# A change to a kernel

A Trainium2 kernel in Tile for eight cores. Each change is traced through the code before it is run; then its result is given, and at the end why.

## The inputs

From the reference program:

~~~python
kernel_name = 'mk_seq_postln_d2_jaxref_r8_84590e'
~~~

The reference program's inputs, by name, type and shape, before any split over the cores:

~~~text
L0_attn_x: bfloat16 [4, 1024, 128]
L0_attn_wq: bfloat16 [128, 1024]
L0_attn_wk_down: bfloat16 [128, 64]
L0_attn_wv_down: bfloat16 [128, 64]
L0_attn_wk_up: bfloat16 [32, 128]
L0_attn_wv_up: bfloat16 [32, 128]
L0_attn_wo: bfloat16 [1024, 128]
L0_ffn_rhs: bfloat16 [128, 128]
L1_attn_W_KQV: bfloat16 [384, 128]
L1_attn_W_O: bfloat16 [128, 128]
L1_ffn_W1: bfloat16 [512, 128]
L1_ffn_b1: bfloat16 [512]
L1_ffn_W2: bfloat16 [128, 512]
L1_ffn_b2: bfloat16 [128]
~~~

## The kernel

This version passes the check below. Parts that the changes do not touch are left out, as marked.

~~~python
import numpy as np
import concourse.bass as bass
import concourse.tile as tile
from concourse import mybir
from concourse.libnrt import (
    TRN2_NUM_CORES_PER_NODE,
    PhysicalAddress,
    get_dma_mask_from_physical,
    logical_to_physical_core_id,
)
BF = mybir.dt.bfloat16
F32 = mybir.dt.float32
ACTF = mybir.ActivationFunctionType
ALU = mybir.AluOpType
AX = mybir.AxisListType
ENG = mybir.EngineType
NODE = TRN2_NUM_CORES_PER_NODE
EPS = 1e-5
FC = 1
MAGIC = 12582912.0
GROUPS = [list(range(8))]
def input_shard_spec():
    return {}
def _phys_of(node_parity):
    return [logical_to_physical_core_id(lg, node_parity, trn_type="TRN2") for lg in range(NODE)]
def _bits(mask):
    return [e for e in range(16) if mask >> e & 1]
def _tables():
    import ml_dtypes
    bf = ml_dtypes.bfloat16
    r = np.arange(64)
    own = (r[:, None] <= r[None, :]).astype(np.float32)
    strict = (r[:, None] < r[None, :]).astype(np.float32)
    mask = np.zeros((2, 128, 128), np.float32)
    mask[0] = np.concatenate([np.tile(own, (1, 2)), np.tile(strict, (1, 2))], axis=0)
    mask[1] = np.concatenate([np.tile(own, (1, 2)), np.tile(own, (1, 2))], axis=0)
    inv = 1.0 / 10000.0 ** (np.arange(0, 8, 2, dtype=np.float32) / 8.0)
    pos = np.arange(1024, dtype=np.float32)
    fr = inv[:, None] * pos[None, :]
    fr = np.repeat(fr, 2, axis=0)
    fr = np.tile(fr, (16, 1))
    fr = fr.reshape(128, 4, 128, 2).transpose(3, 0, 1, 2)
    cs = np.stack([np.cos(fr), np.sin(fr)], axis=2)
    qsel = np.zeros((128, 4), np.float32)
    for p in range(128):
        qsel[p, (p // 8) % 4] = 1.0
    bsel = np.repeat(np.eye(4, dtype=np.float32)[:, :, None], 128, axis=2).astype(bf)
    return bsel, np.where(mask > 0, 0.0, -1e38).astype(bf), cs.astype(bf), qsel.astype(bf)
PE_WARM, PE_WARM_AT = 0.62, 12500
LAT = {
    ("PE", "DVE"): 200, ("PE", "ACT"): 200, ("PE", "POOL"): 200, ("DVE", "PE"): 178, ("ACT", "PE"): 176, ("POOL", "PE"): 170,
    ("ACT", "DVE"): 155, ("DVE", "ACT"): 170, ("DVE", "DVE"): 127, ("POOL", "DVE"): 75, ("DVE", "POOL"): 155,
    ("POOL", "POOL"): 100, ("PE", "PE"): 0, ("ACT", "ACT"): 0, ("POOL", "ACT"): 100, ("ACT", "POOL"): 155,
}
class Op:
    def __init__(self, eng, dur, fn, deps, acq, rel, ready, bias):
        self.eng, self.dur, self.fn, self.acq, self.rel, self.ready, self.bias = eng, dur, fn, acq, rel, ready, bias
        self.alts, self.cold = None, False
        if isinstance(eng, dict):
            self.alts, self.eng = eng, next(iter(eng))
            self.dur = eng[self.eng]
        self.deps = [d if isinstance(d, tuple) else (d, None) for d in deps if d is not None]
        self.users = []
        self.rank = None
class Hold:
    def __init__(self, kind):
        self.kinds = (kind,) if isinstance(kind, str) else kind
        self.kind, self.slot, self.left = None, None, 0
class Planner:
    def __init__(self, slots):
        self.ops = []
        self.bias, self.cold = 0, False
        self.slots = {k: list(range(n)) for k, n in slots.items()}
    def op(self, eng, dur, fn, *deps, acq=None, rel=None, ready=0):
        o = Op(eng, dur, fn, deps, acq, rel, ready, self.bias)
        o.cold = self.cold
        if rel is not None:
            rel.left += 1
        for d, _ in o.deps:
            d.users.append(o)
        self.ops.append(o)
        return o
    def lat(self, d, o, extra):
        return LAT[(d.eng, o.eng)] if extra is None else extra
    def pick(self, hold):
        for n, k in enumerate(hold.kinds):
            if len(self.slots[k]) > n:
                return k
        return None
    def run(self):
        for o in reversed(self.ops):
            best = 0
            for u in o.users:
                for d, e in u.deps:
                    if d is o:
                        best = max(best, u.rank + self.lat(o, u, e))
            o.rank = best + (int(o.dur * PE_WARM) if o.eng == "PE" and not o.cold else o.dur)
        free = {}
        waiting = {}
        for eng in ("PE", "DVE", "POOL", "ACT"):
            waiting[eng] = [o for o in self.ops if eng == o.eng or (o.alts and eng in o.alts)]
            free[eng] = 0
        for o in self.ops:
            o.end = None
        t, left = 0, len(self.ops)
        releases = []
        while left:
            progressed = False
            nxt = []
            for r in list(releases):
                if r[0] <= t:
                    r[1].left -= 1
                    if r[1].left == 0:
                        self.slots[r[1].kind].append(r[1].slot)
                        self.slots[r[1].kind].sort()
                    releases.remove(r)
                else:
                    nxt.append(r[0])
            for eng, lst in waiting.items():
                if free[eng] > t:
                    nxt.append(free[eng])
                    continue
                cand = []
                for o in lst:
                    if any(d.end is None for d, _ in o.deps):
                        continue
                    rt = max([o.ready] + [d.end + self.lat(d, o, e) for d, e in o.deps])
                    if rt > t:
                        nxt.append(rt)
                        continue
# ... lines 131 to 133 left out
                if cand:
                    o = max(cand, key=lambda c: c.rank + c.bias)
                    for l in waiting.values():
                        if o in l:
# ... lines 138 to 155 left out
            if not progressed:
                t = min(n for n in nxt if n > t)
def kernel(tc: tile.TileContext, ins: dict, outs: list) -> None:
    nc = tc.nc
# ... lines 160 to 167 left out
    def pool(**kw):
        g = tc.tile_pool(**kw)
        pools.append(g)
        return g.__enter__()
    K = pool(name="konst", bufs=1)
    W = pool(name="work", bufs=4)
    PP = pool(name="probs", bufs=6)
    PS = pool(name="psum", bufs=1, space=bass.MemoryType.PSUM)
    s_tiles = [PS.tile([128, 2, 512], F32, tag=f"S{i}", name=f"S{i}") for i in range(3)]
    acc_t = PS.tile([128, 512], F32, tag="acc", name="acc")
    mt_t = PS.tile([128, 512], F32, tag="mt", name="mt")
    V, A, G, T = nc.vector, nc.scalar, nc.gpsimd, nc.tensor
    def as_bf(ap):
        return ap.bitcast(BF)
    def acopy(dst, src):
        A.activation(dst, src, ACTF.Copy)
    def mm(o, l, r, start=True, stop=True, skip=False):
        T.matmul(o, lhsT=l, rhs=r, start=start, stop=stop, skip_group_check=skip)
    pid_s = nc.sync.partition_id()
    par_s, bat_s = pid_s % 2, pid_s // 2
    x = ins["L0_attn_x"]
    xk = K.tile([128, 8, 128], BF, name="xk")
    xv = x.rearrange("b (kb r two) d -> b two r kb d", two=2, r=64)
    ident = K.tile([128, 128], BF, name="ident")
    wq = K.tile([128, 1024], BF, name="wq")
    wku = K.tile([32, 128], BF, name="wku")
    wvu = K.tile([32, 128], BF, name="wvu")
    wkd = K.tile([128, 64], BF, name="wkd")
    wvd = K.tile([128, 64], BF, name="wvd")
    xres = K.tile([128, 4, 128], BF, name="xres")
    wo = K.tile([128, 8, 128], BF, name="wo")
    rhs = K.tile([128, 128], BF, name="rhs")
    wkqv = K.tile([128, 3, 128], BF, name="wkqv")
    wo1 = K.tile([128, 128], BF, name="wo1")
    w1 = K.tile([128, 4, 128], BF, name="w1")
    w2 = K.tile([128, 512], BF, name="w2")
    b1r = K.tile([4, 128], BF, name="b1r")
    bsel = K.tile([4, 4, 128], BF, name="bsel")
    b1T = K.tile([128, 4], F32, name="b1T")
    b2 = K.tile([1, 128], BF, name="b2")
    maskt = K.tile([128, 128], BF, name="maskt")
    csT = K.tile([128, 2, 2, 4, 128], BF, name="csT")
    qself = K.tile([128, 4], BF, name="qself")
    warm = K.tile([1, 2], F32, name="warm")
# ... lines 212 to 219 left out
    nc.sync.dma_start(out=xk[64:128, 2:8], in_=xv[bass.ds(bat_s, 1), bass.ds(1 - par_s, 1), :, 2:8, :])
    G.memset(ident[:], 1.0)
    G.affine_select(
        out=ident[:], in_=ident[:], pattern=[[1, 128]], compare_op=ALU.is_equal, fill=0.0, base=0, channel_multiplier=-1
    )
    G.dma_start(out=wku[:], in_=ins["L0_attn_wk_up"][:, :])
# ... lines 226 to 234 left out
    for half, dyn in ((0, par_s), (1, 1 - par_s)):
        nc.sync.dma_start(out=csT[:, half], in_=t_cs[bass.ds(dyn, 1), :, :, :, :])
    nc.sync.dma_start(out=w1[:], in_=ins["L1_ffn_W1"].rearrange("(b f) e -> f b e", b=4))
    nc.sync.dma_start(out=w2[:], in_=ins["L1_ffn_W2"][:, :])
    nc.sync.dma_start(out=b1r[:], in_=ins["L1_ffn_b1"].rearrange("(b f) -> b f", b=4))
    nc.sync.dma_start(out=bsel[:], in_=t_bsel[:, :, :])
    nc.sync.dma_start(out=b2[:], in_=ins["L1_ffn_b2"].unsqueeze(0))
    pd = [K.tile([128, 2, 2, 256], BF, name=f"pd{i}") for i in range(4)]
    v0 = K.tile([128, 8, 2, 33], BF, name="v0")
    v1 = K.tile([128, 8, 16, 9], BF, name="v1")
    neghalf = K.tile([128, 1], F32, name="neghalf")
    ones_f = K.tile([128, 128], F32, name="ones_f")
    ones_b = K.tile([1, 128], BF, name="ones_b")
    ones_c = K.tile([128, 1], BF, name="ones_c")
    x2T = K.tile([128, 4, 2, 128], BF, name="x2T")
    every = [K.tile([128, 8, 128 if c != FC else 130], BF, name=f"every{c}") for c in range(4)]
    recs = K.tile([128, 96], F32, name="recs")
    safe = K.tile([128, 2, 96], F32, name="safe")
    flagf = K.tile([1, 1], F32, name="flagf")
    flag = K.tile([1, 1], mybir.dt.int32, name="flag")
# ... lines 255 to 258 left out
    G.memset(ones_f[:], 1.0)
    G.memset(ones_b[:], 1.0)
    G.memset(ones_c[:], 1.0)
    G.memset(v1[:, :, :, 8:9], 1.0)
    for t in every:
        V.memset(t[:], 0.0)
    P = Planner({"S": 3, "mt": 1})
    op = P.op
    def copy_op(n, dst, src, *deps, alts=("DVE", "ACT"), **kw):
        durs = {"DVE": 65 + n, "ACT": 52 + 0.833 * n}
        def f(eng):
            (V.tensor_copy if eng == "DVE" else acopy)(dst() if callable(dst) else dst, src())
        return op({e: int(durs[e]) for e in alts}, 0, f, *deps, **kw)
    def M():
        h = P.current
        return mt_t if h is None or h.kind == "mt" else s_tiles[h.slot][:, 0, :]
    def S(h):
        return s_tiles[h.slot]
    xT = K.tile([128, 8, 2, 64], BF, name="xT")
    wkuT = K.tile([128, 32], BF, name="wkuT")
    wqT = [K.tile([128, 4, 128], BF, name=f"wqT{i}") for i in range(2)]
    wqk = K.tile([128, 4, 2, 2, 32], BF, name="wqk")
    wkd4 = K.tile([128, 2, 2, 32], BF, name="wkd4")
# ... lines 282 to 285 left out
    def f():
        for h in range(8):
            T.transpose(as_bf((acc_t if h < 4 else S(hq)[:, 0, :])[:, 64 * (h % 4) : 64 * (h % 4) + 64]), wq[:, h * 128 : (h + 1) * 128], ident[:])
    o_wqT = op("PE", 856, f, acq=hq, ready=3150)
    hk = Hold("mt")
    o_kuT = op("PE", 107, lambda: T.transpose(as_bf(mt_t[:, 0:16]), wku[:], ident[0:32, 0:32]), acq=hk, ready=3300)
    c_kuT = op("DVE", 85, lambda: V.tensor_copy(wkuT[:], as_bf(mt_t[:, 0:16])), o_kuT, rel=hk)
    c_wq0 = op("DVE", 331, lambda: V.tensor_copy(wqT[0][:].rearrange("p a b -> p (a b)"), as_bf(acc_t[:, 0:256])), o_wqT)
    c_wq1 = op("ACT", 478, lambda: acopy(wqT[1][:].rearrange("p a b -> p (a b)"), as_bf(S(hq)[:, 0, 0:256])), o_wqT, rel=hq)
    hx0 = Hold("S")
    def f():
        for i in range(2):
            T.transpose(as_bf(S(hx0)[:, 0, 64 * i : 64 * i + 64]), xk[:, i, :], ident[:])
    o_x0 = op("PE", 214, f, acq=hx0, ready=4650)
    c_x0 = op("DVE", 198, lambda: V.tensor_copy(xT[:, 0:2].rearrange("p a h r -> p (a h r)"), as_bf(S(hx0)[:, 0, 0:128])), o_x0, rel=hx0)
    hqk = Hold("S")
    def f():
        for h in range(8):
            for i in range(2):
                mm((acc_t if i == 0 else S(hqk)[:, 0, :])[:, 32 * h : 32 * h + 32], wqT[h // 4][:, h % 4, :], wkuT[:])
    o_qk = op("PE", 432, f, c_wq0, c_wq1, c_kuT, acq=hqk)
    def qk_src(i):
        return (acc_t if i == 0 else S(hqk)[:, 0, :])[:, 0:256].rearrange("p (g j l) -> p j g l", g=2, l=32)
# ... lines 309 to 311 left out
    def f():
        for i in range(6):
            T.transpose(as_bf(S(hx1)[:, 0, 64 * i : 64 * i + 64]), xk[:, 2 + i, :], ident[:])
    o_x1 = op("PE", 642, f, acq=hx1, ready=6200)
    c_x1 = [
# ... lines 317 to 322 left out
    k0 = K.tile([128, 2, 1024], BF, name="k0")
    V.memset(k0[:], 0.0)
    q0 = K.tile([128, 4, 4, 128], BF, name="q0")
# ... lines 326 to 329 left out
        def b1_():
            return mt_t if c == 0 else S(h1)[:, 0, :]
        def f():
            t = b1_()
            mm(t[:, 0:256], wkd4[:].rearrange("p g u l -> p (g u l)"), xT[:, 2 * c : 2 * c + 2].rearrange("p a h r -> p (a h r)"))
            for i in range(2):
                mm(t[:, 256 + 64 * i : 320 + 64 * i], xT[:, 2 * c + i].rearrange("p h r -> p (h r)"), wvd[:])
# ... lines 337 to 356 left out
        def q_bank(j2):
            return acc_t if c == 0 and j2 == 0 else S(h2)[:, j2, :]
        def f():
            for j in range(4):
                mm(
                    q_bank(j // 2)[:, 128 * (j % 2) : 128 * (j % 2) + 128],
                    wqk[:, j].rearrange("p g u l -> p (g u l)"),
                    xT[:, 2 * c : 2 * c + 2, 0, :],
                )
# ... lines 366 to 380 left out
    wvo = K.tile([128, 2, 128], BF, name="wvo")
    rhsq = K.tile([128, 128], BF, name="rhsq")
    rsc_b = K.tile([128, 128], F32, name="rsc_b")
    wvuT = K.tile([128, 32], BF, name="wvuT")
    rT = K.tile([128, 128], BF, name="rT")
    def vop(dur, fn, *deps, **kw):
        return op("DVE", dur, fn, *deps, **kw)
    def quantize_ops(src, dep, n, wd):
        am = W.tile([128, 1], F32, tag="am" + n, name="am")
        sc = W.tile([128, 1], F32, tag="sc" + n, name="sc")
        ri = W.tile([128, 1], F32, tag="ri" + n, name="ri")
        y = W.tile([128, 128], F32, tag="qy" + n, name="qy")
        q = W.tile([128, 128], BF, tag="qq" + n, name="qq")
# ... lines 394 to 396 left out
        o = vop(196, lambda: V.tensor_scalar(y[:], src, ri[:, 0:1], MAGIC, op0=ALU.mult, op1=ALU.add), o)
        o = vop(135, lambda: V.tensor_scalar(y[:], y[:], MAGIC + 127.0, MAGIC - 127.0, op0=ALU.min, op1=ALU.max), o)
        o = op(
            {"DVE": 135, "POOL": 230}, 0,
# ... lines 401 to 404 left out
    def f():
        T.transpose(as_bf(S(hA)[:, 0, 0:16]), wvu[:], ident[0:32, 0:32])
        T.transpose(as_bf(S(hA)[:, 0, 64:128]), rhs[:], ident[:])
    o = op("PE", 134, f, acq=hA, ready=5400)
    c_vu = copy_op(32, wvuT[:], lambda: as_bf(S(hA)[:, 0, 0:16]), o, rel=hA)
    c_rT = copy_op(128, rT[:], lambda: as_bf(S(hA)[:, 0, 64:128]), o, rel=hA)
    o_rq, o_rsc, rsc, rq = quantize_ops(rT[:], c_rT, "r", 0)
    dg = K.tile([128, 128], F32, name="dg")
    o_dg = op("POOL", 400, lambda: G.tensor_scalar(dg[:], ident[:], rsc[:, 0:1], None, op0=ALU.mult), o_rsc)
    hB = Hold("S")
    def f():
        for g in range(2):
            for h in range(4):
                mm(S(hB)[32 * h : 32 * h + 32, 0, 128 * g : 128 * g + 128], wvuT[:], wo[:, 4 * g + h, :], skip=True)
    o = op("PE", 323, f, c_vu, acq=hB, ready=8000)
    c_wvo = copy_op(256, wvo[:].rearrange("p g d -> p (g d)"), lambda: S(hB)[:, 0, 0:256], o, rel=hB)
    hC = Hold("S")
    def f():
        T.transpose(as_bf(S(hC)[:, 0, 0:64]), rq[:], ident[:])
        mm(S(hC)[:, 0, 128:256], ones_f[:], dg[:])
    o = op("PE", 533, f, o_rq, o_dg, acq=hC)
    c_rq = copy_op(128, rhsq[:], lambda: as_bf(S(hC)[:, 0, 0:64]), o, rel=hC)
    c_rsc = copy_op(128, rsc_b[:], lambda: S(hC)[:, 0, 128:256], o, rel=hC)
    qsel_b = K.tile([128, 4, 128], BF, name="qsel_b")
    o_qs = op(
        "POOL", 900, lambda: G.tensor_copy(qsel_b[:], qself[:].unsqueeze(2).to_broadcast([128, 4, 128])), ready=9000
    )
    wT1 = K.tile([128, 5, 128], BF, name="wT1")
    wo1T = K.tile([128, 128], BF, name="wo1T")
    hD = Hold("S")
    def f():
        for i in range(4):
            T.transpose(as_bf(S(hD)[:, 0, 64 * i : 64 * i + 64]), wkqv[:, i, :] if i < 3 else wo1[:], ident[:])
    o = op("PE", 428, f, acq=hD, ready=9000)
    c_wT = copy_op(
        384, wT1[:, 0:5:2, :], lambda: as_bf(S(hD)[:, 0, 0:192]).rearrange("p (a b) -> p a b", b=128), o, rel=hD
    )
    c_wo1 = copy_op(128, wo1T[:], lambda: as_bf(S(hD)[:, 0, 192:256]), o, rel=hD)
    c_rot = None
    for i in range(2):
        d2 = wT1[:, 2 * i + 1, :].rearrange("p (a two) -> p a two", two=2)
        s2 = wT1[:, 2 * i, :].rearrange("p (a two) -> p a two", two=2)
        o = op("POOL", 332, lambda d2=d2, s2=s2: G.tensor_scalar(d2[:, :, 0], s2[:, :, 1], -1.0, None, op0=ALU.mult), c_wT)
        c_rot = op("POOL", 176, lambda d2=d2, s2=s2: G.tensor_copy(d2[:, :, 1], s2[:, :, 0]), (o, 0), (c_rot, 0) if c_rot else None)
    w1T = K.tile([128, 4, 128], BF, name="w1T")
    w2T = K.tile([128, 4, 128], BF, name="w2T")
    c_ffw = {}
    def ternary(key, src, dst, rdy):
        n = key
        rs = K.tile([128, 1], F32, name="rs" + n)
        th = K.tile([128, 3], F32, name="th" + n)
        lo = K.tile([128, 512], BF, name="lo" + n)
        hi = K.tile([128, 512], BF, name="hi" + n)
        wt = K.tile([128, 512], BF, name="wt" + n)
        o = vop(602, lambda: V.tensor_reduce(rs[:], src, axis=AX.X, op=ALU.add, apply_absolute_value=True), ready=rdy)
        h = Hold(("mt", "S"))
        o = op("PE", 60, lambda: mm(M()[:, 0:1], ones_f[:], rs[:]), o, acq=h)
        o = vop(69, lambda: V.tensor_scalar(th[:, 0:1], M()[:, 0:1], 1.0 / 65536.0, 1e-8, op0=ALU.mult, op1=ALU.max), o, rel=h)
        o1 = vop(69, lambda: V.tensor_scalar(th[:, 1:2], th[:, 0:1], -0.5, None, op0=ALU.mult), o)
        o2 = vop(69, lambda: V.tensor_scalar(th[:, 2:3], th[:, 0:1], 0.5, None, op0=ALU.mult), o)
        o1 = vop(263, lambda: V.tensor_scalar(lo[:], src, th[:, 1:2], None, op0=ALU.is_lt), o1)
        o2 = vop(263, lambda: V.tensor_scalar(hi[:], src, th[:, 2:3], None, op0=ALU.is_gt), o2)
        o = vop(335, lambda: V.tensor_tensor(wt[:], hi[:], lo[:], op=ALU.subtract), o1, o2)
        h = Hold(("mt", "S"))
        def f():
            for i in range(4):
                T.transpose(as_bf(M()[:, 64 * i : 64 * i + 64]), wt[:, i * 128 : (i + 1) * 128], ident[:])
        o = op("PE", 428, f, o, acq=h)
        c_ffw[key] = vop(331, lambda: V.tensor_copy(dst[:].rearrange("p a b -> p (a b)"), as_bf(M()[:, 0:256])), o, rel=h)
    P.bias = 10000
    hb1 = Hold(("mt", "S"))
    o = op("PE", 60, lambda: T.transpose(as_bf(M()[:, 0:2]), b1r[:], ident[0:4, 0:4]), acq=hb1, ready=12500)
    c_b1 = op("DVE", 70, lambda: V.tensor_copy(b1T[:], as_bf(M()[:, 0:2])), o, rel=hb1)
    ternary("w1", w1[:].rearrange("p a b -> p (a b)"), w1T, 40000)
    ternary("w2", w2[:], w2T, 40000)
    P.bias = 0
    def layernorm_ops(src, dst, dep, n, psum=False, rel=None):
        st = W.tile([128, 6], F32, tag="st" + n, name="st")
        mv = W.tile([128, 2], F32, tag="mv" + n, name="mv")
        rs = W.tile([128, 1], F32, tag="rs" + n, name="rs")
        o = vop(202, lambda: V.bn_stats(st[:], src()), dep)
        o = vop(75, lambda: V.bn_aggr(mv[:], st[:]), o)
        def f():
            G.tensor_scalar(rs[:], mv[:, 1:2], EPS, None, op0=ALU.add)
            G.tensor_tensor(rs[:], rs[:], neghalf[:], op=ALU.pow)
        o = op("POOL", 790, f, o)
        return vop(
            319 if psum else 196,
            lambda: V.tensor_scalar(dst, src(), mv[:, 0:1], rs[:, 0:1], op0=ALU.subtract, op1=ALU.mult),
            o, rel=rel,
        )
    def copy_through_psum(pe_dur, pe_fn, deps, n, dst, src, bf=True):
        h = Hold(("mt", "S"))
        o = op("PE", pe_dur, pe_fn, *deps, acq=h)
        def f(eng):
            (V.tensor_copy if eng == "DVE" else acopy)(dst, src())
        return op({"DVE": int(65 + n * (0.52 if bf else 1.04)), "ACT": int(52 + 0.833 * n)}, 0, f, o, rel=h)
    def through_psum(pe_dur, pe_fn, deps, dve_dur, dve_fn, ready=0):
        h = Hold(("mt", "S"))
        o = op("PE", pe_dur, pe_fn, *deps, acq=h, ready=ready)
        return vop(dve_dur, dve_fn, o, rel=h)
    k1 = K.tile([128, 4, 8, 2, 64], BF, name="k1")
    o_k1z = [op("POOL", 900, lambda t=t: G.memset(k1[:, t], 0.0)) for t in range(4)]
    q1 = K.tile([128, 4, 4, 128], BF, name="q1")
    x2 = [K.tile([128, 128], BF, name=f"x2_{c}") for c in range(4)]
    x3b = [K.tile([128, 128], BF, name=f"x3b_{c}") for c in range(4)]
    x3T = K.tile([128, 4, 128], BF, name="x3T")
    yo = [K.tile([128, 128 if c != FC else 132], BF, name=f"yo{c}") for c in range(4)]
    K1, Q1, V1, X3T = [None] * 4, [None] * 4, [None] * 4, [None] * 4
    same = _phys_of(0) == _phys_of(1)
    n_arms = NODE if same else 4 * NODE
    def arm_target(arm, r):
        ph = _phys_of(arm.node_id_4 & 1)[arm.logical - arm.logical % 8 + r]
        pa = PhysicalAddress.from_phys(ph)
        return pa, get_dma_mask_from_physical(arm.pa.phys, ph)
    def xchg_x2(c):
        for arm in tc.SwitchCoreId([ENG.Pool], n=n_arms):
            pa, mask = arm_target(arm, (arm.logical % 8) ^ 1)
            eng = _bits(mask)[:16]
            cc.remote_dma(
                x2T[:, c, 1, :], x2T[:, c, 0, :], remote_sem=cc.sems[c], pid=pa.pnc, routing_id=pa.rid,
                dma_engine_mask=sum(1 << e for e in eng),
            )
            cc.wait_inc(cc.sems[c], len(eng), acquire=[x2T[:, c, 1, :]])
    def yo_part(c, parity):
        return yo[c][:] if c != FC else yo[c][:, 2 * parity : 2 * parity + 130]
    def send_out(c):
        for arm in tc.SwitchCoreId([ENG.Pool], n=n_arms):
            rank = arm.logical % 8
            if rank == 0:
                G.tensor_copy(every[c][:, 0, :], yo_part(c, 0))
                if c > 0:
                    cc.wait_inc(cc.sems[3 + c], 28 if c == 1 else 14, acquire=[every[i][:] for i in ((0, 1) if c == 1 else (c,))])
            else:
                pa, mask = arm_target(arm, 0)
                eng = _bits(mask)
                eng = [eng[(2 * rank) % len(eng)], eng[(2 * rank + 1) % len(eng)]]
                cc.remote_dma(
                    every[c][:, rank, :], yo_part(c, rank % 2), remote_sem=cc.sems[4 if c < 2 else 3 + c], pid=pa.pnc,
                    routing_id=pa.rid, dma_engine_mask=sum(1 << e for e in eng), local_sem=cc.sems[7],
                )
                cc.wait_inc(cc.sems[7], 2, acquire_for_writing=[yo[c][:]], block_collective=c == 3)
        if c == 0:
            return
        if c == 1:
            store(0)
        store(c)
    def store(c):
        ov = out.rearrange("b (c r p) d -> c r b (p d)", c=4, p=2)
        ev = every[c][:].rearrange("q (b p) d -> q b (p d)", p=2)
        nc.sync.dma_start(out=ov[c], in_=ev if c != FC else ev[:, :, 2:258], cond=pid_s == 0)
    def tail0_math(on, dep, res, x2_dst):
        onf = on[:].rearrange("p h l -> p (h l)")
        oT = W.tile([128, 2, 128], BF, tag="oT", name="oT")
        r1 = W.tile([128, 128], F32, tag="r1", name="r1")
        x1 = W.tile([128, 128], F32, tag="x1", name="x1")
        qT = W.tile([128, 128], BF, tag="qT", name="qT")
        f0 = W.tile([128, 128], F32, tag="f0", name="f0")
        def f():
            for i in range(2):
                T.transpose(as_bf(M()[:, 64 * i : 64 * i + 64]), onf[:, i * 128 : (i + 1) * 128], ident[:])
        o = copy_through_psum(214, f, [dep], 256, oT[:].rearrange("p a b -> p (a b)"), lambda: as_bf(M()[:, 0:128]))
        def f():
            for i in range(2):
                mm(M()[:, 0:128], oT[:, i, :], wvo[:, i, :], start=i == 0, stop=i == 1)
        o = through_psum(214, f, [o, c_wvo], 202, lambda: V.tensor_tensor(r1[:], M()[:, 0:128], res, op=ALU.add))
        ox1 = layernorm_ops(lambda: r1[:], x1[:], o, "a")
        o, _, sc, q = quantize_ops(x1[:], ox1, "l", 0)
        o = copy_through_psum(
            107, lambda: T.transpose(as_bf(M()[:, 0:64]), q[:], ident[:]), [o], 128, qT[:], lambda: as_bf(M()[:, 0:64])
        )
        o = through_psum(
            107, lambda: mm(M()[:, 0:128], qT[:], rhsq[:]), [o, c_rq],
            263, lambda: V.scalar_tensor_tensor(f0[:], M()[:, 0:128], sc[:, 0:1], rsc_b[:], op0=ALU.mult, op1=ALU.mult),
        )
        o = vop(202, lambda: V.tensor_tensor(f0[:], f0[:], x1[:], op=ALU.add), o, c_rsc)
        return layernorm_ops(lambda: f0[:], x2_dst, o, "b")
    def tail0(c, on, dep):
        o = tail0_math(on, dep, xres[:, c, :], x2[c][:])
        o = copy_through_psum(
            107, lambda: T.transpose(as_bf(M()[:, 0:64]), x2[c][:], ident[:]), [o], 128, x2T[:, c, 0, :], lambda: as_bf(M()[:, 0:64])
        )
        ox = op("POOL", 300, lambda: xchg_x2(c), o)
        qa = W.tile([128, 128], BF, tag="qa", name="qa")
        qb = W.tile([128, 128], BF, tag="qb", name="qb")
        qs_ = W.tile([128, 128], BF, tag="qs", name="qs")
        h = Hold(("mt", "S"))
        def f():
            for i in range(2):
                mm(M()[:, i * 128 : (i + 1) * 128], wT1[:, 2 + i, :], x2T[:, c, 0, :])
        o = op("PE", 214, f, o, c_rot, acq=h)
        oa = vop(202, lambda: V.tensor_tensor(qa[:], M()[:, 0:128], csT[:, 0, 0, c, :], op=ALU.mult), o, rel=h)
        ob = vop(202, lambda: V.tensor_tensor(qb[:], M()[:, 128:256], csT[:, 0, 1, c, :], op=ALU.mult), o, rel=h)
        o = vop(135, lambda: V.tensor_tensor(qs_[:], qa[:], qb[:], op=ALU.add), oa, ob, o_qs)
        Q1[c] = [
            vop(
                335,
                lambda: V.tensor_tensor(
                    q1[:, c],
                    qs_[:].unsqueeze(1).to_broadcast([128, 4, 128]),
                    qsel_b[:],
                    op=ALU.mult,
                ),
                o,
            )
        ]
        ta = W.tile([128, 2, 128], BF, tag="ta", name="ta")
        tb = W.tile([128, 2, 128], BF, tag="tb", name="tb")
        hk = Hold(("mt", "S"))
        def f():
            for i in range(2):
                mm(M()[:, i * 256 : (i + 1) * 256], wT1[:, i, :], x2T[:, c].rearrange("p h r -> p (h r)"))
        o = op("PE", 427, f, (ox, 2000), c_rot, acq=hk)
        oa = vop(335, lambda: V.tensor_tensor(ta[:], M()[:, 0:256].rearrange("p (h r) -> p h r", h=2), csT[:, :, 0, c, :], op=ALU.mult), o, rel=hk)
        ob = vop(335, lambda: V.tensor_tensor(tb[:], M()[:, 256:512].rearrange("p (h r) -> p h r", h=2), csT[:, :, 1, c, :], op=ALU.mult), o, rel=hk)
        K1[c] = [
            op(
                {"DVE": 202, "POOL": 480},
                0,
                lambda eng, t=t: (V if eng == "DVE" else G).tensor_tensor(
                    k1[32 * t : 32 * t + 32, t, 2 * c : 2 * c + 2].rearrange("p k h r -> p h k r"),
                    ta[32 * t : 32 * t + 32].rearrange("p h (k r) -> p h k r", k=2),
                    tb[32 * t : 32 * t + 32].rearrange("p h (k r) -> p h k r", k=2),
                    op=ALU.add,
                ),
                oa, ob, o_k1z[t],
            )
            for t in range(4)
        ]
        def f():
            for i in range(2):
                for h_ in range(2):
                    mm(
                        M()[64 * h_ : 64 * h_ + 64, i * 128 : (i + 1) * 128],
                        x2T[:, c, h_, 64 * i : 64 * i + 64], wT1[:, 4, :], skip=True,
                    )
        V1[c] = copy_through_psum(
            428, f, [(ox, 2000), c_wT], 256, v1[:, 2 * c : 2 * c + 2, :, 0:8],
            lambda: M()[:, 0:256].rearrange("p (a h d) -> p a h d", a=2, h=16), bf=False,
        )
    def tail1a_math(on, dep, x2_, x3b_, x3T_):
        aT = W.tile([128, 128], BF, tag="aT", name="aT")
        r3 = W.tile([128, 128], F32, tag="r3", name="r3")
        o = through_psum(
            107, lambda: T.transpose(as_bf(M()[:, 0:64]), on[:].rearrange("p h d -> p (h d)"), ident[:]), [dep],
            131, lambda: V.tensor_copy(aT[:], as_bf(M()[:, 0:64])),
        )
        o = through_psum(
            107, lambda: mm(M()[:, 0:128], aT[:], wo1T[:]), [o, c_wo1],
            202, lambda: V.tensor_tensor(r3[:], M()[:, 0:128], x2_, op=ALU.add),
        )
        o = layernorm_ops(lambda: r3[:], x3b_, o, "c")
        return through_psum(
            107, lambda: T.transpose(as_bf(M()[:, 0:64]), x3b_, ident[:]), [o],
            131, lambda: V.tensor_copy(x3T_, as_bf(M()[:, 0:64])),
        )
    def tail1a(c, on, dep):
        X3T[c] = tail1a_math(on, dep, x2[c][:], x3b[c][:], x3T[:, c, :])
    def tail1b_math(c, x3t_done, x3b_, x3T_, yo_, last_scores, last_exp):
        g = W.tile([128, 4, 128], BF, tag="g", name="g")
        if c < 3:
            h = Hold("S")
            h_ = lambda: S(h)[:, 0, :]
            t_ = lambda: S(h)[:, 1, 0:128]
            hold1, hold2 = {"acq": h}, {}
        else:
            h = Hold("mt")
            h_ = lambda: acc_t[:, :]
            t_ = lambda: mt_t[:, 0:128]
            hold1, hold2 = {}, {"acq": h}
        if c == 3:
            o0 = op(
                "PE", 427, lambda: mm(h_(), b1r[:], bsel[:].rearrange("p b r -> p (b r)"), stop=False, skip=True),
                state["norm"],
            )
        else:
            o0 = None
        def f():
            for b in range(4):
                mm(h_()[:, 128 * b : 128 * b + 128], w1T[:, b, :], x3T_, start=c < 3, skip=True)
        o1 = op("PE", 428, f, x3t_done, o0, c_ffw["w1"], (last_scores, 0) if last_scores else None, **hold1)
        def f():
            mm(t_(), ident[:], x3b_, stop=False)
            mm(t_(), ones_b[:], b2[:], start=False, stop=False)
        o2 = op("PE", 214, f, o1, **hold2)
        gs = []
        parts = ((0, 1, 2, 3),) if c < 3 else ((0, 1), (2, 3))
        for bs in parts:
            def f(bs=bs):
                if c == 3:
                    A.activation(
                        g[:, bs[0] : bs[-1] + 1, :].rearrange("p b r -> p (b r)"), h_()[:, 128 * bs[0] : 128 * bs[-1] + 128], ACTF.Gelu
                    )
                    return
                for b in bs:
                    A.activation(g[:, b, :], h_()[:, 128 * b : 128 * b + 128], ACTF.Gelu, bias=b1T[:, b : b + 1])
            gs.append(op("ACT", 265 if c == 3 else 1004 + (1283 if c == 0 else 0), f, o1, last_exp, c_b1))
        for bs, o in zip(parts, gs):
            def f(bs=bs):
                for b in bs:
                    mm(t_(), g[:, b, :], w2T[:, b, :], start=False, stop=b == 3)
            o = o2 = op("PE", 107 * len(bs), f, o, (o2, 0), c_ffw["w2"])
        return layernorm_ops(t_, yo_, o, "d", psum=True, rel=h)
    def tail1b(c, last_scores, last_exp):
        return tail1b_math(c, X3T[c], x3b[c][:], x3T[:, c, :], yo[c][:] if c != FC else yo[c][:, 2:130], last_scores, last_exp)
    pd_use, pf_use = [None] * 4, [None] * 6
    counts = {"pd": 0, "pf": 0}
    state = {"sc": None, "exp": None}
    def batch(layer, c, jobs, diag, acc):
        h = Hold("S")
        box = {}
        def f_sc(i):
            s = S(h)
            kT, heads, q, vs = jobs[i][:4]
            if diag:
                sv = s[:, i, 0:384].rearrange("p (u w) -> p u w", u=2)
                mm(sv[:, :, 0:128], ident[:], maskt[:].unsqueeze(1).to_broadcast([128, 2, 128]), stop=False, skip=True)
                for kb, lo, hi, o0, o1 in ((2 * c + 1, 64, 128, 0, 64), (2 * c, 0, 128, 64, 192)):
                    mm(sv[:, :, o0:o1], kT(kb), q[:, :, lo:hi], start=False, stop=kb == 2 * c, skip=True)
            else:
                mm(s[:, i, :].rearrange("p (u w) -> p u w", u=4), kT(jobs[i][4]), q)
        kdeps = [d for ds in (K0 if layer == 0 else K1)[: c + 1] for d in ds]
        qdeps = (Q0 if layer == 0 else Q1)[c]
        vdeps = (V0 if layer == 0 else V1)[: c + 1]
        o_sc = op(
            "PE", 528 if diag else 424, lambda: f_sc(0), *kdeps, *qdeps, (state["sc"], 0) if state["sc"] else None, acq=h
        )
        o_sc = op("PE", 528 if diag else 424, lambda: f_sc(1), (o_sc, 0))
        state["sc"] = o_sc
        scale = 128.0**-0.5 if layer == 0 else 8.0**-0.5
        if diag:
            n = counts["pd"]
            counts["pd"] += 1
            p = pd[n % 4]
            prev = pd_use[n % 4]
            def f_exp():
                A.activation(p[:, :, :, 64:256], S(h)[:, :, 0:384].rearrange("p i (u w) -> p i u w", u=2), ACTF.Exp, scale=scale)
            o_exp = op("ACT", 691, f_exp, o_sc, (state["exp"], 0) if state["exp"] else None, prev, rel=h)
            o_p = o_exp
        else:
            n = counts["pf"]
            counts["pf"] += 1
            p = PP.tile([128, 2, 4, 128], BF, tag="pf", name="pf")
            prev = pf_use[n % 6]
            def f_exp():
                A.activation(p[:].rearrange("p i u w -> p i (u w)"), S(h)[:], ACTF.Exp, scale=scale)
            o_p = o_exp = op("ACT", 904, f_exp, o_sc, (state["exp"], 0) if state["exp"] else None, prev, rel=h)
        state["exp"] = o_exp
        def f_pv():
            todo = []
            for i, job in enumerate(jobs):
                for u, hd in enumerate(job[1]):
                    if diag:
                        todo.append((hd, p[:, i, u, 0:128], job[3](hd, 2 * c + 1)))
                        todo.append((hd, p[:, i, u, 128:256], job[3](hd, 2 * c)))
                    else:
                        todo.append((hd, p[:, i, u, :], job[3](hd, job[4])))
            for n_, (hd, l, r) in enumerate(todo):
                acc["left"] -= 1
                mm(acc["ap"][:, hd, :], l, r, start=not acc["started"], stop=acc["left"] == 0, skip=True)
                acc["started"] = True
        acc["left"] += 4 * len(jobs) if not diag else 2 * sum(len(j[1]) for j in jobs)
        o_pv = op("PE", 424 if not diag else 240, f_pv, o_p, *vdeps, acc["after"])
        if diag:
            pd_use[n % 4] = o_pv
        else:
            pf_use[n % 6] = o_pv
        acc["pvs"].append(o_pv)
    prev_norm = None
    for layer in range(2):
        nh, l = ((8, 33), (16, 9))[layer]
        for c in range(4):
            ap = acc_t[:, 0 : nh * l].rearrange("p (h l) -> p h l", l=l)
            acc = {"ap": ap, "started": False, "left": 0, "after": prev_norm, "pvs": []}
            if layer == 0:
                kT = lambda g: (lambda kb: k0[:, g, kb * 128 : (kb + 1) * 128])
                vs = lambda h, kb: v0[:, kb, h // 4, :]
                for g in range(2):
                    batch(0, c, [
                        (kT(g), [4 * g + 2 * up, 4 * g + 2 * up + 1], q0[:, c, 2 * up : 2 * up + 2, :], vs) for up in range(2)
                    ], True, acc)
                for kp in range(c):
                    for g in range(2):
                        batch(0, c, [
                            (kT(g), range(4 * g, 4 * g + 4), q0[:, c, :, :], vs, 2 * kp + i)
                            for i in range(2)
                        ], False, acc)
            else:
                kT = lambda t: (lambda kb: k1[:, t, kb].rearrange("p h r -> p (h r)"))
                vs = lambda h, kb: v1[:, kb, h, :]
                for pr in range(2):
                    for up in range(2):
                        batch(1, c, [
                            (kT(t), [4 * t + 2 * up, 4 * t + 2 * up + 1], q1[:, c, 2 * up : 2 * up + 2, :], vs)
                            for t in (2 * pr, 2 * pr + 1)
                        ], True, acc)
                for kb in range(2 * c):
                    for pr in range(2):
                        batch(1, c, [
                            (kT(t), range(4 * t, 4 * t + 4), q1[:, c, :, :], vs, kb) for t in (2 * pr, 2 * pr + 1)
                        ], False, acc)
            r0_ = 32 * layer + nh * c
            rec = recs[:, r0_ : r0_ + nh].unsqueeze(2)
            on = W.tile([128, nh, l - 1], BF, tag=f"on{layer}", name="on")
# ... lines 809 to 827 left out
    o = vop(165, lambda: V.scalar_tensor_tensor(safe[:, 1], recs[:], 2.0**40, safe[:, 0], op0=ALU.is_le, op1=ALU.mult), o)
    o = vop(165, lambda: V.tensor_reduce(safe[:, 0, 0:1], safe[:, 1], axis=AX.X, op=ALU.min), o)
    o_safe = vop(
        69, lambda: V.tensor_scalar(yo[FC][:].rearrange("p (a f) -> p a f", f=2)[:, 0:66:65], safe[:, 0, 0:1].unsqueeze(1).to_broadcast([128, 2, 2]), -1.0, 1.0, op0=ALU.mult, op1=ALU.add), o
    )
    P.bias = 0
    for c in range(4):
        op("POOL", 550, lambda c=c: send_out(c), outs_[c], *([o_safe] if c == FC else []))
    with tc.collective(replica_groups=GROUPS, sems=8, shared_outs=[x2T[:, :, 1, :]] + [e[:] for e in every]) as cc:
        with tc.manual_schedule(engines={ENG.PE, ENG.Activation, ENG.DVE, ENG.Pool}):
            P.run()
    mm(mt_t[0:1, 0:8], ones_c[:], every[FC][:].rearrange("q (b p) d -> q b (p d)", p=2)[:, :, 0:260:259])
    V.tensor_reduce(flagf[:], mt_t[0:1, 0:8], axis=AX.X, op=ALU.add)
    V.tensor_copy(flag[:], flagf[:])
    unsafe = nc.values_load(flag[0:1, 0:1], min_val=0, max_val=1024)
    P.current = None
    def run_now(eng, dur, fn, *deps, acq=None, rel=None, ready=0):
        if acq is not None:
            acq.slot = 2
        fn("DVE") if isinstance(eng, dict) else fn()
    keypos = K.tile([128, 1024], F32, name="keypos")
    qpos = K.tile([128, 8], F32, name="qpos")
    neg = K.tile([128, 1024], F32, name="neg")
    sx = K.tile([128, 8, 128], BF, name="sx")
    sxT = K.tile([128, 1024], BF, name="sxT")
    sk0 = K.tile([32, 2, 1024], BF, name="sk0")
    sv0 = K.tile([128, 8, 64], BF, name="sv0")
    sq0 = K.tile([32, 8, 128], BF, name="sq0")
    sx2 = K.tile([128, 8, 128], BF, name="sx2")
    sx2T = K.tile([128, 1024], BF, name="sx2T")
    csn = K.tile([8, 2, 1024], BF, name="csn")
    sk1 = K.tile([8, 16, 1024], BF, name="sk1")
    sq1 = K.tile([8, 16, 128], BF, name="sq1")
    sv1 = K.tile([128, 8, 128], BF, name="sv1")
    sta = K.tile([8, 512], BF, name="sta")
    stb = K.tile([8, 512], BF, name="stb")
    ssc = K.tile([128, 1024], F32, name="ssc")
    spr = K.tile([128, 1024], BF, name="spr")
    spT = K.tile([128, 1024], BF, name="spT")
    smx = K.tile([128, 1], F32, name="smx")
    ssum = K.tile([128, 1], F32, name="ssum")
    son0 = K.tile([128, 8, 32], BF, name="son0")
    son1 = K.tile([128, 16, 8], BF, name="son1")
    sres = K.tile([128, 128], BF, name="sres")
    sx2c = K.tile([128, 128], BF, name="sx2c")
    sx3 = K.tile([128, 128], BF, name="sx3")
    sx3T = K.tile([128, 128], BF, name="sx3T")
    syo = K.tile([128, 128], BF, name="syo")
    def transposes(dst, src):
        for i in range(8):
            T.transpose(as_bf(s_tiles[2][:, 0, 64 * i : 64 * i + 64]), src(i), ident[:])
        V.tensor_copy(dst, as_bf(s_tiles[2][:, 0, :]))
    def softmax_head(n, q, k, v, scale, dst):
# ... lines 881 to 894 left out
    def causal(qt):
        V.tensor_scalar(neg[:], keypos[:], qpos[:, bass.ds(qt, 1)], -3e38, op0=ALU.is_gt, op1=ALU.mult)
    with tc.If(unsafe > 0, preferred_fallthrough_block=False):
        op = run_now
        G.iota(keypos[:], pattern=[[1, 1024]], base=0, channel_multiplier=0, allow_small_or_imprecise_dtypes=True)
# ... lines 900 to 963 left out
~~~

## The check

Each version is built for the chip and then run in the instruction-level simulator with its race detector on. The run must end, and the outputs must be finite and agree with the reference within bounds. A version can fail by a data race, a semaphore race, a deadlock, NaN or inf, wrong values, a read of memory that it has not written, or a refusal by the build. The simulator fills memory that was never written with NaN and refuses most reads of bytes that still belong to an earlier tile. Tile gives a tile its slot at its first write; tiles of one tag take their slots in the order in which the code first writes them, while other ready work may be reordered; a deadlock over slots is found when the kernel is built. The race detector takes semaphore waits and drains, with what follows from them, as order. Queue order serves between TensorE's matmuls and transposes, except in the row-tile case below; on another engine it does not order a compute instruction's write after an earlier compute instruction's read, whatever the distance. It also counts as data races, when nothing orders them, two engines on one PSUM bank and 32-partition quadrant, reads included; two matmuls from different row tiles of one tiling mode into one bank and quadrant; and two Pool instructions in which different Q7 cores both read or both write the same 16 partitions, the cores being counted from each operand's start partition. A wait on an engine's compute instruction covers its earlier compute instructions. Most reads of SBUF or PSUM bytes last written under another tensor's name are refused, padding included.

## Change 1, to the kernel above

~~~diff
--- before.py
+++ after.py
@@ -513,6 +513,12 @@
     K1, Q1, V1, X3T = [None] * 4, [None] * 4, [None] * 4, [None] * 4
     same = _phys_of(0) == _phys_of(1)
     n_arms = NODE if same else 4 * NODE
+    N_ENG = min(
+        len(_bits(get_dma_mask_from_physical(_phys_of(p)[lg], _phys_of(p)[lg - lg % 8])))
+        for p in range(2)
+        for lg in range(NODE)
+        if lg % 8
+    )
     def arm_target(arm, r):
         ph = _phys_of(arm.node_id_4 & 1)[arm.logical - arm.logical % 8 + r]
         pa = PhysicalAddress.from_phys(ph)
@@ -534,16 +540,16 @@
             if rank == 0:
                 G.tensor_copy(every[c][:, 0, :], yo_part(c, 0))
                 if c > 0:
-                    cc.wait_inc(cc.sems[3 + c], 28 if c == 1 else 14, acquire=[every[i][:] for i in ((0, 1) if c == 1 else (c,))])
+                    cc.wait_inc(cc.sems[3 + c], 2 * 7 * N_ENG if c == 1 else 7 * N_ENG, acquire=[every[i][:] for i in ((0, 1) if c == 1 else (c,))])
             else:
                 pa, mask = arm_target(arm, 0)
                 eng = _bits(mask)
-                eng = [eng[(2 * rank) % len(eng)], eng[(2 * rank + 1) % len(eng)]]
+                eng = eng[rank % (len(eng) // N_ENG) :: len(eng) // N_ENG][:N_ENG]
                 cc.remote_dma(
                     every[c][:, rank, :], yo_part(c, rank % 2), remote_sem=cc.sems[4 if c < 2 else 3 + c], pid=pa.pnc,
                     routing_id=pa.rid, dma_engine_mask=sum(1 << e for e in eng), local_sem=cc.sems[7],
                 )
-                cc.wait_inc(cc.sems[7], 2, acquire_for_writing=[yo[c][:]], block_collective=c == 3)
+                cc.wait_inc(cc.sems[7], N_ENG, acquire_for_writing=[yo[c][:]], block_collective=c == 3)
         if c == 0:
             return
         if c == 1:
@@ -679,14 +685,18 @@
             )
         else:
             o0 = None
+        def f_res():
+            mm(t_(), ident[:], x3b_, stop=False)
+            mm(t_(), ones_b[:], b2[:], start=False, stop=False)
         def f():
             for b in range(4):
                 mm(h_()[:, 128 * b : 128 * b + 128], w1T[:, b, :], x3T_, start=c < 3, skip=True)
-        o1 = op("PE", 428, f, x3t_done, o0, c_ffw["w1"], (last_scores, 0) if last_scores else None, **hold1)
-        def f():
-            mm(t_(), ident[:], x3b_, stop=False)
-            mm(t_(), ones_b[:], b2[:], start=False, stop=False)
-        o2 = op("PE", 214, f, o1, **hold2)
+            if c < 3:
+                f_res()
+        o1 = op(
+            "PE", 428 + (214 if c < 3 else 0), f, x3t_done, o0, c_ffw["w1"], (last_scores, 0) if last_scores else None, **hold1
+        )
+        o2 = op("PE", 214, f_res, o1, **hold2) if c == 3 else o1
         gs = []
         parts = ((0, 1, 2, 3),) if c < 3 else ((0, 1), (2, 3))
         for bs in parts:
~~~

### Trace

1. The hunks in order.
   - Hunk 1 adds `N_ENG`, a Python minimum over engine masks. It touches no memory.
   - Hunk 2, `send_out`: the wait amounts on `cc.sems[3 + c]` (4, 5, 6) become multiples of `N_ENG`. The sender's engine list becomes a strided slice. The wait on `cc.sems[7]` becomes `N_ENG`. Buffers `every[c]` and `yo[c]` keep their shapes.
   - Hunk 3, `tail1b_math`: the residual and bias matmuls into `t_()` become `f_res`. For c < 3 they join the first op and for c == 3 they stay a separate op. PSUM touched: both banks of an S tile, or `acc_t` and `mt_t`.

2. `N_ENG`, the names. The minimum calls `get_dma_mask_from_physical(_phys_of(p)[lg], _phys_of(p)[lg - lg % 8])`. `arm_target(arm, 0)` calls it with `arm.pa.phys` and `_phys_of(arm.node_id_4 & 1)[arm.logical - arm.logical % 8 + 0]`. The argument order is the same, source then destination, and the parity values 0 and 1 are those that `& 1` can give. `_phys_of` has `NODE` entries, so `lg` stays inside the list. `if lg % 8` drops rank 0, which never sends in `send_out`. Every pair that can send is therefore in the minimum, and `N_ENG` is at most every sender's `len(eng)`. `_bits` and `_phys_of` are module functions. The receiver and the senders use one number.

3. Does the slice always give exactly `N_ENG` engines? Let L = `len(eng)`, N = `N_ENG`, step = L // N, which is at least 1 as L >= N. The start is rank % step, at most step - 1, and the last index needed is (step - 1) + (N - 1) * step = N * step - 1 <= L - 1. By hand:
   - L = 16, N = 4: step 4. Rank 1 takes indices 1, 5, 9, 13; rank 4 takes 0, 4, 8, 12; rank 7 takes 3, 7, 11, 15.
   - L = N = 8: step 1, start 0, all eight for every rank.
   - L = 6, N = 4: step 1, the first four by `[:N_ENG]`.

   Four, eight and four: exactly N each time, and all distinct, so `sum(1 << e for e in eng)` has N bits.

4. Do the increments add up? In the passing code two engines per sender, seven senders, give the literal 14, and 28 for two chunks on one semaphore; `xchg_x2` waits `len(eng)` on its own count. So the increment is one per engine in the mask.
   - c = 0: seven senders raise `cc.sems[4]` by 7N; rank 0 does not wait.
   - c = 1: another 7N on `cc.sems[4]`; rank 0 waits `2 * 7 * N_ENG`, the whole amount, before reading `every[0]` and `every[1]`.
   - c = 2: `cc.sems[5]`, wait 7N. c = 3: `cc.sems[6]`, wait 7N.

   With N = 16 the largest wait is 224. Could a partial sum of c = 0 and c = 1 meet the wait early? Only the full 14N meets it. That agrees with the Trainium skill's page on DMA, which says that only the full count means all data has landed and that engines finish independently.

5. The local side: `cc.wait_inc(cc.sems[7], N_ENG, acquire_for_writing=[yo[c][:]], ...)`. Each sender raises its own `sems[7]` by N for one DMA and waits N on the same Pool queue before the next chunk's send, so only one transfer at a time uses that semaphore. Rank 0's arm has no send and no `cc.wait_inc` on it. No mixing of increments arises.

6. Shape against engine count. Source `yo_part` is [128, 128], or [128, 130] for chunk 1; destination `every[c][:, rank, :]` is the same. The slowest dim is 128 partitions. If N is 1, 2, 4, 8 or 16 it divides 128. Could N be 3 or 6? The mask table is not printed. `xchg_x2` already gives a [128, 128] copy every bit of its mask, but for a neighbour's route, which is rank 0's only for rank 1. A residual doubt, resting on an unseen table. Distinct ranks write distinct `every[c][:, rank, :]` columns, so more engines at once do not overlap.

7. Hunk 3, c < 3. `h = Hold("S")`, `h_` is `S(h)[:, 0, :]`, `t_` is `S(h)[:, 1, 0:128]`. The tile is [128, 2, 512] F32, 2 KiB per index, so these are two banks. The merged op issues four `mm(h_()...)` with `start=True`, each a complete group of 128 columns, then `mm(t_(), ident, x3b_, stop=False)` starting bank 1, then the `ones_b`/`b2` matmul with `start=False, stop=False`. Does a start in bank 0 clear bits of bank 1? The Trainium skill's PSUM page says the zero region is the 2 KiB bank holding the output, so no. The later `w2T` matmuls continue with `start=False` and `stop=b == 3`. The instruction order into `t_` is unchanged.

8. Bank sharing with ACT. Gelu ops depend on `o1` and read bank 0. Formerly the residual matmuls could run on PE beside them in bank 1; now they are issued before. The `w2T` matmuls depend on the Gelu op and write bank 1. Neither arrangement puts PE and ACT into one bank. `bn_stats` and the last `tensor_scalar` read bank 1 after `o`.

9. Operands of the moved matmuls. `x3b_` is written by `layernorm_ops(..., x3b_, o, "c")`, which precedes the transpose and copy ending in `x3t_done`, a dep of `o1`. `ident` and `ones_b` are memset earlier and `b2` is loaded by DMA before the planner. So all are written before, under their own names, and Tile places the waits.

10. Planner bookkeeping. For c < 3, `o2` is `o1`; the loop makes `op("PE", 107 * 4, f, o, (o2, 0), c_ffw["w2"])`, with `gs[0]` and `o1` as deps, both earlier in `P.ops`. `acq=h` sits on `o1`, and the only `rel=h` is in `layernorm_ops`, so `left` is 1 as before. Removing the separate op takes away no acquire: `hold2` was `{}` for c < 3. The S slot is taken at the same op and released at the same op, so no new cycle over slots forms. Parts of `run` are left out, but its printed rank and readiness handle a single dep pair per producer.

11. c == 3. `h = Hold("mt")`, `hold1` empty, `hold2` acquires `mt`. `o1` is the old op: duration 428 + 0, and `f` skips `f_res`. `o2` is `op("PE", 214, f_res, o1, acq=h)`. At run time `f_res` uses `mt_t` after the acquire, as before. The `b1r` seed into `acc_t` is untouched.

12. Late binding. `f` is redefined inside the loops, but `op` receives the function object; `f_res`, `t_` and `c` are never rebound in this call. On the fallback path `run_now` sets `acq.slot = 2` before `fn()`, so `S(h)` resolves inside the merged `f`; `o1` is `None`, and `o2 = None` goes only into ignored deps.

13. Does the planner's altered order break tile order? `W` has four buffers and tags `g` and the `d` statistics are taken once per chunk, four in all during the plan. A changed order between chunks makes no tile wait for a slot there.

14. Weighing. No fault was met. The riskiest new access is rank 0's copy-out after counted arrivals, closed by `[:N_ENG]` on the senders together with `7 * N_ENG` on the receiver. The remaining doubt is an engine count from the mask table that the remote DMA would not accept. The forecast is that the version passes.

Verdict before the run: it passes the check (chance of passing: 88 in 100).

### Result

The version passed the check.

## Why change 1 passed

A near version deadlocked:

~~~text
concourse.bass_interp.DeadlockException: Deadlock detected!
 Core 0 deadlocked waiting for Sem105 (collective_4_88), sem=160 is_ge 224 in instruction I-26500
 Core 0 deadlocked waiting for Sem111 (DVE_88), sem=206 is_ge 208 in instruction I-9804
~~~

From that version to this one:

~~~diff
--- before.py
+++ after.py
@@ -18,5 +18,4 @@
 EPS = 1e-5
 FC = 1
-N_ENG = 16
 MAGIC = 12582912.0
 GROUPS = [list(range(8))]
@@ -515,4 +514,10 @@
     same = _phys_of(0) == _phys_of(1)
     n_arms = NODE if same else 4 * NODE
+    N_ENG = min(
+        len(_bits(get_dma_mask_from_physical(_phys_of(p)[lg], _phys_of(p)[lg - lg % 8])))
+        for p in range(2)
+        for lg in range(NODE)
+        if lg % 8
+    )
     def arm_target(arm, r):
         ph = _phys_of(arm.node_id_4 & 1)[arm.logical - arm.logical % 8 + r]
@@ -540,4 +545,5 @@
                 pa, mask = arm_target(arm, 0)
                 eng = _bits(mask)
+                eng = eng[rank % (len(eng) // N_ENG) :: len(eng) // N_ENG][:N_ENG]
                 cc.remote_dma(
                     every[c][:, rank, :], yo_part(c, rank % 2), remote_sem=cc.sems[4 if c < 2 else 3 + c], pid=pa.pnc,
~~~

The easiest break is the count that core 0 expects. For c == 1 it announces `2 * 7 * N_ENG` on `cc.sems[4]`, while each sender adds one per bit of its own engine mask. The two agree when every sender uses exactly `N_ENG` engines.

Two lines ensure that. The `min(...)` runs over every possible sender's mask towards its rank 0, so `N_ENG` never exceeds `len(eng)`. The slice `eng[rank % (len(eng) // N_ENG) :: len(eng) // N_ENG][:N_ENG]` then cuts each list to exactly that many.

The near version had `N_ENG = 16` and no slice. Core 0 waited for 2 * 7 * 16 = 224 on `collective_4_88` and the semaphore stopped at 160, that is 80 per chunk from seven senders instead of 112. Some masks towards rank 0 therefore hold fewer than 16 engines; three of 16 and four of 8 would give 80, but the message does not print the masks. The stalled DVE wait, 206 of 208, is likely a consequence, not a separate cause.

The rule comes from the code and the message: announced total equals the sum of mask bits. The merged residual matmuls are safe because `t_()` lies in the other bank of the S tile, outside the zero region of the `h_()` starts.

On a chip. No chip run of this version is shown, and a pass in the simulator leaves that open.

The trace in hindsight. The forecast was right. Steps 3 and 4 decided it: every slice has exactly N engines, and seven senders over two chunks give 14N.

Step 5 is false where it says the sender "waits N on the same Pool queue before the next chunk's send, so only one transfer at a time uses that semaphore". By default `cc.wait_inc` itself executes nothing; later writes of `yo[c]` wait, and of these four calls only c == 3, with `block_collective=c == 3`, is itself a wait that holds Pool. Several sends may be in flight; the announced counts accumulate. The step's closing "No mixing of increments arises" falls with it: increments of several sends can meet on `cc.sems[7]`, and the c == 3 wait is for their accumulated total.

The pass settles step 6's doubt about an engine count that the copy would refuse, in the simulator only. Step 10 leaned on the left-out part of `run`.

To carry over. When a change sets how many engines a remote DMA uses, check that each sender's mask has exactly as many bits as the receiver's announced total assumes, for every source and target pair and not only a full mask.
